# A change to a kernel

A Trainium2 kernel in raw Bass for eight cores. Each change is traced through the code before it is run; then its result is given, and at the end why.

## The inputs

From the reference program:

~~~python
kernel_name = 'mk_recurrent_d1_jaxref_1024_2796e7'
def setup_inputs(seed: int = 0):
    np.random.seed(seed)
    _w = jnp.asarray
    def _L0_attn_setup():
        import jax, jax.numpy as jnp
        import numpy as np
        PALACE_N = 64
        PALACE_BLOCK = 8
        def _palace_base():
            pid = jnp.arange(PALACE_N) // PALACE_BLOCK
            intra = pid[:, None] == pid[None, :]
            return jnp.where(intra, 1.0, 0.5).astype(jnp.float32)
        def _get_mask(T, inter_palace_weight):
            base = _palace_base()
            ii = jnp.arange(T) % PALACE_N
            base_T = base[ii[:, None], ii[None, :]]
            intra = (base_T == 1.0).astype(jnp.float32)
            inter = (base_T < 1.0).astype(jnp.float32)
            return intra + jax.nn.sigmoid(inter_palace_weight) * inter
        key = jax.random.key(seed)
        ks = jax.random.split(key, 5)
        B, T, D = (4, 2048, 1024)
        x = jax.random.normal(ks[0], (B, T, D), dtype=jnp.float32)
        s = 1.0 / np.sqrt(D)
        Wq = jax.random.normal(ks[1], (D, D), dtype=jnp.float32) * s
        Wk = jax.random.normal(ks[2], (D, D), dtype=jnp.float32) * s
        Wv = jax.random.normal(ks[3], (D, D), dtype=jnp.float32) * s
        inter_palace_weight = jnp.float32(0.1)
        return {'x': x, 'Wq': Wq, 'Wk': Wk, 'Wv': Wv, 'inter_palace_weight': inter_palace_weight}
    _L0_attn_in = _L0_attn_setup()
    def _L0_ffn_setup():
        import jax, jax.numpy as jnp
        import numpy as np
        EPS = 1e-05
        def _quantize(W):
            gamma = jnp.mean(jnp.abs(W))
            return jnp.clip(jnp.round(W / (gamma + EPS)), -1.0, 1.0)
        key = jax.random.key(seed)
        k_x, k_w1, k_b1, k_w2, k_b2 = jax.random.split(key, 5)
        n_embd = 1024
        d_ff = 4 * n_embd
        B, S = (4, 4096)
        bound1 = 1.0 / np.sqrt(n_embd)
        bound2 = 1.0 / np.sqrt(d_ff)
        x = jax.random.normal(k_x, (B, S, n_embd), dtype=jnp.float32)
        W1 = jax.random.uniform(k_w1, (d_ff, n_embd), jnp.float32, -bound1, bound1)
        b1 = jax.random.uniform(k_b1, (d_ff,), jnp.float32, -bound1, bound1)
        W2 = jax.random.uniform(k_w2, (n_embd, d_ff), jnp.float32, -bound2, bound2)
        b2 = jax.random.uniform(k_b2, (n_embd,), jnp.float32, -bound2, bound2)
        return {'x': x, 'W1': W1, 'b1': b1, 'W2': W2, 'b2': b2}
    _L0_ffn_in = _L0_ffn_setup()
    _d = {
        "L0_attn_x": _L0_attn_in["x"],
        "L0_attn_Wq": _L0_attn_in["Wq"],
        "L0_attn_Wk": _L0_attn_in["Wk"],
        "L0_attn_Wv": _L0_attn_in["Wv"],
        "L0_attn_inter_palace_weight": _L0_attn_in["inter_palace_weight"],
        "L0_ffn_W1": _L0_ffn_in["W1"],
        "L0_ffn_b1": _L0_ffn_in["b1"],
        "L0_ffn_W2": _L0_ffn_in["W2"],
        "L0_ffn_b2": _L0_ffn_in["b2"],
    }
    _x0 = _d["L0_attn_x"]
    _d["L0_attn_x"] = jax.random.normal(jax.random.fold_in(jax.random.key(seed), 1), (8, 2048, 1024), dtype=_x0.dtype)
    del _x0
    return _d
~~~

## The kernel

This version passes the check below.

~~~python
import contextlib
import numpy as np
import concourse.bass as bass
import concourse.mybir as mybir
from concourse.bass_utils import run_bass_kernel_spmd
F32 = mybir.dt.float32
BF16 = mybir.dt.bfloat16
AF = mybir.ActivationFunctionType
ALU = mybir.AluOpType
AX = mybir.AxisListType
T, D, F = 2048, 1024, 4096
H, HD = 16, 64
HP = H // 2
DC = D // 128
KC = T // 128
TS = T // 512
NQ = 4
FCQ = F // NQ // 128
NITP = HP * TS
NGR = NITP * KC // 2
NGAM = F * D // (128 * 2048)
ARENA = 206816
XR = 4
PR = 3
AR = 3
QR = 4
SR = 3
GR = 3
ER = 8
RR = 24
PRE = [("K", 0, 0), ("Q", 0), ("K", 0, 1), ("K", 0, 2), ("K", 0, 3)]
FFN = []
for _q in range(NQ):
    FFN += [("F1", _q, fc, ts) for fc in range(FCQ) for ts in range(TS)]
    FFN += [("F2", _q, dc, ts) for dc in range(DC) for ts in range(TS)]
F_OF = {u: i for i, u in enumerate(FFN)}
THR_AT = (20, 56)
FFN_FROM = 24
def build_slots():
    slot = [None] * NGR
    for i in range(1, NITP):
        slot[8 * i - 3] = ("Q", i)
    for hp in range(1, HP):
        for ts, back in enumerate((16, 13, 10, 7)):
            slot[32 * hp - back] = ("K", hp, ts)
    free = [g for g in range(NGR) if slot[g] is None]
    vs = [("V", tc) for tc in range(KC)]
    fs = list(FFN)
    for g in free:
        if vs:
            slot[g] = vs.pop(0)
        elif g >= FFN_FROM:
            slot[g] = fs.pop(0)
    return slot, fs
def den_at(g):
    return g // 8 - 1 if g >= 10 and g % 8 == 2 else None
SLOT, TAIL = build_slots()
RING = list(PRE)
for _g in range(NGR):
    if den_at(_g) is not None:
        RING.append(("D", den_at(_g)))
    if _g in THR_AT:
        RING.append(("THR", THR_AT.index(_g)))
    if SLOT[_g] is not None:
        RING.append(SLOT[_g])
UNITS = [u for u in RING if u[0] != "D"] + TAIL
NPRE = len(PRE)
U_OF = {u: i for i, u in enumerate(UNITS)}
LASTF2 = [("F2", NQ - 1, dc, ts) for dc in range(DC) for ts in range(TS)]
RBANKS = (5, 6, 7)
TBANKS = (0, 1, 2, 3, 5, 6, 7, 4)
BANK = {u: RBANKS[n % 3] for n, u in enumerate(RING)}
BANK.update({u: TBANKS[n % 8] for n, u in enumerate(TAIL)})
PREV = {u: RING[n - 3] for n, u in enumerate(RING) if n >= 3}
for _n, _u in enumerate(TAIL):
    if _n >= 8:
        PREV[_u] = TAIL[_n - 8]
    elif BANK[_u] in RBANKS:
        PREV[_u] = [u for u in RING if BANK[u] == BANK[_u]][-1]
UPPER = {u: n for n, u in enumerate([u for u in RING[NPRE:] if u[0] != "THR"])}
ON_ACT = {u for u in TAIL if u[0] == "F1"} | set(LASTF2)
for _g in range(NGR):
    if SLOT[_g] is not None and SLOT[_g][0] == "V":
        ON_ACT.add(SLOT[_g])
    if SLOT[_g] is not None and SLOT[_g][0] == "F1" and _g % 8 not in (1, 2) and (_g < THR_AT[1] or SLOT[_g][3] % 2 == 1):
        ON_ACT.add(SLOT[_g])
EV_AT = {}
_n = [0, 0]
for _u in UNITS:
    _n[_u in ON_ACT] += 1
    EV_AT[_u] = _n[_u in ON_ACT]
GAM_AT = {}
for _i in range(2 * NGAM):
    GAM_AT.setdefault((5 * _i) // 8, []).append(_i)
for _i in range(2 * NGAM):
    _g = 21 + (9 * _i) // 8
    GAM_AT.setdefault(_g + (_g % 8 == 0), []).append(2 * NGAM + _i)
NQZ = len(FFN) // 4
def below_at(g):
    return block_at(g, 1)
def above_at(g):
    return block_at(g, 3)
def block_at(g, part):
    if g in (THR_AT[0] + 2, THR_AT[0] + 4):
        return (g - THR_AT[0]) // 2 - 1
    if g < 2 or g % 8 == 0:
        return None
    n = block_after(SLOT[g - 2], part)
    return block_after(SLOT[g - 3], part) if n is None and g % 8 == 1 else n
def block_after(u, part):
    if u in F_OF and F_OF[u] % 4 == part and F_OF[u] // 4 + 2 < NQZ:
        return F_OF[u] // 4 + 2
    return None
STAGE = []
for _g in range(NGR + 2):
    STAGE += [("gam", i // 2) for i in GAM_AT.get(_g, []) if i % 2 == 0]
    if below_at(_g) is not None:
        STAGE.append(("qz", below_at(_g)))
for _u in TAIL:
    if block_after(_u, 1) is not None:
        STAGE.append(("qz", block_after(_u, 1)))
assert len(STAGE) == 2 * NGAM + NQZ
assert [g for g in range(NGR + 2) if below_at(g) == 8][0] > THR_AT[1] + 2
def perm_for(t):
    pid = (np.arange(t) % 64) // 8
    return np.argsort(pid, kind="stable")
def build_nc():
    nc = bass.Bass("TRN2", target_bir_lowering=False)
    xP = nc.dram_tensor("xP", [T, D], F32, kind="ExternalInput").ap()
    xT = nc.dram_tensor("xT", [D, T], F32, kind="ExternalInput").ap()
    wqd = nc.dram_tensor("wqb", [HP * 128, DC * 128], F32, kind="ExternalInput").ap()
    wkd = nc.dram_tensor("wkb", [HP * 128, DC * 128], F32, kind="ExternalInput").ap()
    wvd = nc.dram_tensor("wvb", [2 * 128, DC * 512], F32, kind="ExternalInput").ap()
    w1d = nc.dram_tensor("w1b", [F, D], F32, kind="ExternalInput").ap()
    w2d = nc.dram_tensor("w2b", [F, D], F32, kind="ExternalInput").ap()
    b1d = nc.dram_tensor("b1r", [128, F // 128], F32, kind="ExternalInput").ap()
    b2d = nc.dram_tensor("b2r", [128, DC], F32, kind="ExternalInput").ap()
    ipwd = nc.dram_tensor("ipw", [128, 1], F32, kind="ExternalInput").ap()
    idd = nc.dram_tensor("ident", [128, 128], BF16, kind="ExternalInput").ap()
    outT = nc.dram_tensor("outT", [D, T], F32, kind="ExternalOutput").ap()
    arena = nc.alloc_sbuf_tensor("arena", [128, ARENA], mybir.dt.uint8).ap()
    def at(off, cols, dtype):
        return arena[0:128, off:off + cols * (2 if dtype == BF16 else 4)].bitcast(dtype)
    vt = at(2 * T, HP * KC * 128, BF16)
    s_of = [at(2 * T * p, T, BF16) for p in range(HP)]
    o = 2 * T + 2 * HP * KC * 128
    o_xn = o
    xn = at(o, DC * T, BF16)
    o += 2 * DC * T
    o_att = o
    qb = [at(o + 2048 * i, 1024, BF16) for i in range(2)]
    o += 4096
    kb = [at(o + 2 * T * i, T, BF16) for i in range(2)]
    o += 4 * T
    pt = [at(o + 4096 * i, 2048, BF16) for i in range(PR)]
    o += 4096 * PR
    aq = [at(o + 2048 * i, 1024, BF16) for i in range(AR)]
    o += 2048 * AR
    odd, even = at(o, 1024, BF16), at(o + 2048, 1024, BF16)
    o += 4096
    wq = at(o, 1024, BF16)
    wk = at(o + 2048, 1024, BF16)
    o += 4096
    un = [at(o + 1024 * i, 512, BF16) for i in range(2)]
    lnd = at(o + 2048, 512, F32)
    rcp = at(o + 4096, 512, BF16)
    o += 5120
    o_xr = o_att + 2048 * (ER + 4)
    xr = [at(o_xr + 2048 * i if i < 8 else o_xn + 2048 * (i - 8), 512, F32) for i in range(RR)]
    assert o_xr + 2048 * 8 <= o
    ot = [at(o_att + 2048 * i, 512, F32) for i in range(ER)]
    cb = [at(o_att + 2048 * (ER + i), 512, F32) for i in range(3)]
    gb = [at(o_att + 2048 * (ER + 3) + 1024 * i, 512, BF16) for i in range(2)]
    assert o_att + 2048 * (ER + 4) <= o
    o_y = o
    y = at(o, DC * T, BF16)
    o += 2 * DC * T
    o_h = o
    h = at(o, FCQ * T, BF16)
    o += 2 * FCQ * T
    gam = [at(o_y + 8192 * i, 2048, F32) for i in range(GR)]
    wv = [at(o_h + 20480, DC * 512, BF16), at(o_y + 8192 * GR, DC * 512, BF16)]
    xs = [at(o_h + 4096 * i, 1024, F32) for i in range(XR)]
    xh = [at(o_h + 16384 + 2048 * i, 1024, BF16) for i in range(2)]
    stg = [at(o + 4096 * i, 1024, F32) for i in range(SR)]
    o += 4096 * SR
    wz = [at(o + 2048 * i, 1024, BF16) for i in range(QR)]
    o += 2048 * QR
    ident = at(o, 128, BF16)
    o += 256
    b1r = at(o, F // 128, F32)
    o += 128
    b2r = at(o, DC, F32)
    o += 32
    gred = at(o, 4 * NGAM, F32)
    o += 256
    gsum = [at(o + 32 * i, 1, F32) for i in range(2)]
    thr = [at(o + 64 + 32 * i, 1, F32) for i in range(2)]
    thrn = [at(o + 128 + 32 * i, 1, F32) for i in range(2)]
    o += 192
    onesf = at(o, 128, F32)
    o += 512
    ipwt, sge, sgp, sig, epsT = [at(o + 32 * i, 1, F32) for i in range(5)]
    o += 160
    bst = [at(o + 64 * i, 12, F32) for i in range(2)]
    o += 128
    bmv = [at(o + 32 * i, 2, F32) for i in range(2)]
    lnv = [at(o + 64 + 32 * i, 1, F32) for i in range(2)]
    rsd = [at(o + 128 + 32 * i, 1, F32) for i in range(2)]
    o += 192
    ones = at(o, 64, BF16)
    o += 128
    assert o <= ARENA, o
    PS = nc.alloc_psum_tensor("PS", [128, 4096], F32).ap()
    PSh = PS.bitcast(BF16)
    def bank(i):
        return PS[:, 512 * i:512 * (i + 1)]
    def v_heads(half, kc):
        return vt.rearrange("p (h k c) -> p h k c", h=HP, k=KC)[:, 4 * half:4 * half + 4, kc, :]
    es = contextlib.ExitStack()
    def sem(name):
        return es.enter_context(nc.semaphore(name))
    d_id, d_b1, d_b2, d_ipw = sem("d_id"), sem("d_b1"), sem("d_b2"), sem("d_ipw")
    d_x = [sem(f"d_x{i}") for i in range(XR)]
    d_wv = [sem(f"d_wv{i}") for i in range(2)]
    d_wq, d_wk = sem("d_wq"), sem("d_wk")
    d_gam = [sem(f"d_gam{i}") for i in range(GR)]
    d_stg = [sem(f"d_stg{i}") for i in range(SR)]
    d_xr = [sem(f"d_xr{i}") for i in range(RR)]
    d_out = [sem(f"d_out{i}") for i in range(ER)]
    p_tr, p_v, p_u, p_pv, p_d = sem("p_tr"), sem("p_v"), sem("p_u"), sem("p_pv"), sem("p_d")
    p_s = [sem("p_sa"), sem("p_sb")]
    p_hu, p_hpv = sem("p_hu"), sem("p_hpv")
    a_sg, a_lnv, a_rs, a_xn, a_v = sem("a_sg"), sem("a_lnv"), sem("a_rs"), sem("a_xn"), sem("a_v")
    a_exp, a_ln, a_rc, a_u = sem("a_exp"), sem("a_ln"), sem("a_rc"), sem("a_u")
    v_c, v_sg, v_st, v_mv, v_xh = sem("v_c"), sem("v_sg"), sem("v_st"), sem("v_mv"), sem("v_xh")
    v_u, v_n, v_s, v_t = sem("v_u"), sem("v_n"), sem("v_s"), sem("v_t")
    v_f, v_q = sem("v_f"), sem("v_q")
    v_gam, v_gs, v_thr, v_lt, v_qz = sem("v_gam"), sem("v_gs"), sem("v_thr"), sem("v_lt"), sem("v_qz")
    v_cb, v_o = sem("v_cb"), sem("v_o")
    def wait_out_of_psum(e, units):
        on_v = [EV_AT[u] for u in units if u not in ON_ACT]
        on_a = [EV_AT[u] for u in units if u in ON_ACT]
        if on_v:
            e.wait_ge(v_u, max(on_v))
        if on_a:
            e.wait_ge(a_u, max(on_a))
    def sync_program(e):
        for tc in range(KC):
            if tc >= XR:
                e.wait_ge(v_xh, tc - XR + 1)
            e.dma_start(out=xs[tc % XR][:], in_=xP[tc * 128:(tc + 1) * 128, :]).then_inc(d_x[tc % XR], 16)
            if tc == 0:
                e.dma_start(out=ident[:], in_=idd[:]).then_inc(d_id, 16)
            if tc == XR - 1:
                e.dma_start(out=ipwt[:], in_=ipwd[:]).then_inc(d_ipw, 16)
                e.dma_start(out=b1r[:], in_=b1d[:]).then_inc(d_b1, 16)
                e.dma_start(out=b2r[:], in_=b2d[:]).then_inc(d_b2, 16)
        for kind, i in STAGE:
            if kind == "gam":
                src = (w1d if i < NGAM else w2d)[256 * (i % NGAM):256 * (i % NGAM + 1), :]
                if i >= GR:
                    e.wait_ge(v_gam, 2 * (i - GR + 1))
                e.dma_start(out=gam[i % GR][:], in_=src.rearrange("(b p) n -> p b n", p=128)
                            ).then_inc(d_gam[i % GR], 16)
            else:
                qi, j = i // 16, i % 16
                row = (qi * 8 + j % 8) * 128
                if i >= SR:
                    e.wait_ge(v_qz, i - SR + 1)
                e.dma_start(out=stg[i % SR][:], in_=(w1d if j < 8 else w2d)[row:row + 128, :]
                            ).then_inc(d_stg[i % SR], 16)
    def gpsimd_program(e):
        e.wait_ge(d_x[0], 16)
        e.dma_start(out=wv[0][:], in_=wvd[0:128, :]).then_inc(d_wv[0], 16)
        e.dma_start(out=wk[:], in_=wkd[0:128, :]).then_inc(d_wk, 16)
        e.dma_start(out=wq[:], in_=wqd[0:128, :]).then_inc(d_wq, 16)
        e.wait_ge(v_xh, KC - 4)
        e.dma_start(out=wv[1][:], in_=wvd[128:256, :]).then_inc(d_wv[1], 16)
        for hp in range(1, HP):
            e.wait_ge(p_u, U_OF[("K", hp - 1, TS - 1)] + 1)
            e.dma_start(out=wk[:], in_=wkd[hp * 128:(hp + 1) * 128, :]).then_inc(d_wk, 16)
            e.wait_ge(p_u, U_OF[("Q", hp * TS - 1)] + 1)
            e.dma_start(out=wq[:], in_=wqd[hp * 128:(hp + 1) * 128, :]).then_inc(d_wq, 16)
        e.wait_ge(v_s, NITP)
        for i, u in enumerate(LASTF2):
            dc, ts = u[2], u[3]
            if i == ER:
                e.wait_ge(p_u, U_OF[("F1", NQ - 1, FCQ - 1, TS - 1)] + 1)
            if i >= RR:
                e.wait_ge(v_o, i - RR + 1)
            e.dma_start(out=xr[i % RR][:], in_=xT[dc * 128:(dc + 1) * 128, ts * 512:(ts + 1) * 512]
                        ).then_inc(d_xr[i % RR], 16)
    def tensor_program(e):
        def eight(out, stationary, moving, first=True):
            for c in range(8):
                mm = e.matmul(out, stationary[:, c * 128:(c + 1) * 128], moving[c],
                              start=(first and c == 0), stop=(c == 7))
            mm.then_inc(p_u, 1)
        def eight_half(r, u, stationary, moving):
            rows = slice(64 * r, 64 * r + 64)
            for c in range(8):
                for m in range(2):
                    mm = e.matmul(bank(BANK[u])[64 * m:64 * m + 64, :], stationary[c][rows, 64 * m:64 * m + 64],
                                  moving[c][rows, :], start=(r == 0 and c == 0), stop=(r == 1 and c == 7),
                                  tile_position=(64 * r, 64 * m))
                if c == 7:
                    mm.then_inc(p_u if r == 1 else p_hu, 1)
                yield c == 7
        def wait_for_bank(u):
            if u in PREV:
                if PREV[u][0] == "D":
                    e.wait_ge(a_ln, PREV[u][1] + 1)
                else:
                    wait_out_of_psum(e, [PREV[u]])
        def wait_for_operands(u):
            if u[0] == "K":
                if u[2] == 0:
                    e.wait_ge(d_wk, 16 * (u[1] + 1))
            elif u[0] == "Q":
                if u[1] % TS == 0:
                    e.wait_ge(d_wq, 16 * (u[1] // TS + 1))
            elif u[0] == "V":
                if u[1] == 0:
                    e.wait_ge(d_wv[1], 16)
            else:
                if u[3] == 0:
                    e.wait_ge(v_qz, F_OF[u] // 4 + 1)
                if u[0] == "F2" and u[2] == 0:
                    wait_out_of_psum(e, [("F1", u[1], fc, u[3]) for fc in range(FCQ)])
        def slices(src, ts):
            return [src[:, c * T + ts * 512:c * T + (ts + 1) * 512] for c in range(8)]
        def stationary_of(u):
            return wk if u[0] == "K" else wq if u[0] == "Q" else wz[F_OF[u] // 4 % QR]
        def moving_of(u):
            if u[0] == "K":
                return slices(xn, u[2])
            if u[0] == "Q":
                return slices(xn, u[1] % TS)
            return slices(xn if u[0] == "F1" else h, u[3])
        def unit(u):
            out = bank(BANK[u])
            wait_for_bank(u)
            wait_for_operands(u)
            last = u[0] == "F2" and u[1] == NQ - 1
            if last:
                dc, ts = u[2], u[3]
                wait_out_of_psum(e, [("F2", NQ - 2, dc, ts)])
                e.matmul(out, ident[:], y[:, dc * T + ts * 512:dc * T + (ts + 1) * 512], start=True, stop=False)
            eight(out, stationary_of(u), moving_of(u), first=not last)
        def unit_half(r, u):
            if r == 0:
                wait_for_bank(u)
                wait_for_operands(u)
            else:
                e.wait_ge(p_hu, UPPER[u] + 1)
            if u[0] == "V":
                yield from eight_half(r, u, [xn[:, c * T + u[1] * 128:c * T + (u[1] + 1) * 128] for c in range(8)],
                                      [wv[1][:, c * 512:(c + 1) * 512] for c in range(8)])
            else:
                w = stationary_of(u)
                yield from eight_half(r, u, [w[:, c * 128:(c + 1) * 128] for c in range(8)], moving_of(u))
        def threshold(u):
            wait_for_bank(u)
            e.wait_ge(v_gs, u[1] + 1)
            e.matmul(bank(BANK[u])[:, 0:1], onesf[:], gsum[u[1]][:], start=True, stop=True).then_inc(p_u, 1)
            yield True
        def transposes(tc):
            e.wait_ge(v_xh, tc + 1)
            if tc >= 2:
                e.wait_ge(a_xn, tc - 1)
            for c in range(DC):
                mm = e.transpose(PSh[:, 1024 * (tc % 2) + 128 * c:1024 * (tc % 2) + 128 * (c + 1)],
                                 xh[tc % 2][:, c * 128:(c + 1) * 128], ident[:])
            mm.then_inc(p_tr, 1)
        def v_first(tc):
            e.wait_ge(a_xn, tc + 1)
            if tc >= 2:
                e.wait_ge(a_v, tc - 1)
            for c in range(DC):
                mm = e.matmul(bank(2 + tc % 2), xn[:, c * T + tc * 128:c * T + (tc + 1) * 128],
                              wv[0][:, c * 512:(c + 1) * 512], start=(c == 0), stop=(c == DC - 1))
            mm.then_inc(p_v, 1)
        e.wait_ge(d_id, 16)
        for tc in range(KC):
            transposes(tc)
            if tc == 1:
                e.wait_ge(d_wv[0], 16)
            if tc >= 1:
                v_first(tc - 1)
            if tc >= 4 and tc % 4 == 0:
                unit(("K", 0, tc // 4 - 1))
                if tc == 4:
                    unit(("Q", 0))
        v_first(KC - 1)
        unit(("K", 0, TS - 1))
        def scores(r, g):
            itp, j = g // 8, g % 8
            hp, qs = itp // TS, itp % TS
            rows = slice(64 * r, 64 * r + 64)
            if r == 0:
                if g == 0:
                    e.wait_ge(a_xn, KC)
                    e.wait_ge(a_v, KC)
                if j == 0:
                    wait_out_of_psum(e, [("Q", itp)])
                if j % 2 == 0 and qs == 0:
                    wait_out_of_psum(e, [("K", hp, j // 2)])
            if g >= 1:
                e.wait_ge(a_exp, 2 * g - 1 + r)
            if j // 2 != qs:
                rhs = qb[itp % 2][rows, 256:768]
            elif j % 2 == 0:
                rhs = qb[itp % 2].rearrange("p (b s c) -> p b s c", b=2, s=2)[rows, :, 0, :]
            else:
                rhs = qb[itp % 2].rearrange("p (b s c) -> p b s c", b=2, s=2)[rows, :, 1, :]
            for k in range(2):
                for m in range(2):
                    col = (2 * j + k) * 128 + 64 * m
                    mm = e.matmul(bank(2 * r + k)[64 * m:64 * m + 64, :], kb[hp % 2][rows, col:col + 64], rhs,
                                  start=True, stop=True, tile_position=(64 * r, 64 * m))
                if k == 1:
                    mm.then_inc(p_s[r], 1)
                yield False
        def pv(r, g):
            itp, j = g // 8, g % 8
            hp = itp // TS
            rows = slice(64 * r, 64 * r + 64)
            if r == 0:
                if j == 0 and itp >= 1:
                    e.wait_ge(v_n, itp)
                if g == HP // 2 * TS * 8:
                    wait_out_of_psum(e, [("V", tc) for tc in range(KC)])
                if g >= 1:
                    e.wait_ge(p_pv, 2 * g)
                e.wait_ge(a_exp, 2 * g + 2)
            else:
                e.wait_ge(p_hpv, g + 1)
            for k in range(2):
                kc = 2 * j + k
                for hh in range(2):
                    col = 128 * (hp * KC + kc) + 64 * hh
                    mm = e.matmul(bank(4)[64 * hh:64 * hh + 64, :], vt[rows, col:col + 64],
                                  pt[g % PR][rows, 1024 * k + 512 * hh:1024 * k + 512 * hh + 512],
                                  start=(r == 0 and kc == 0), stop=(r == 1 and kc == KC - 1),
                                  tile_position=(64 * r, 64 * hh))
                if r == 1:
                    mm.then_inc(p_pv, 1)
                elif k == 1:
                    mm.then_inc(p_hpv, 1)
                yield False
        def den(r, itp):
            u = ("D", itp)
            rows = slice(64 * r, 64 * r + 64)
            if r == 0:
                wait_for_bank(u)
                e.wait_ge(v_q, 2 * itp + 2)
            else:
                e.wait_ge(p_hu, UPPER[u] + 1)
            for k in range(2):
                for hh in range(2):
                    mm = e.matmul(bank(BANK[u])[64 * hh:64 * hh + 64, :], ones[rows, :],
                                  aq[(2 * itp + k) % AR][rows, 512 * hh:512 * hh + 512],
                                  start=(r == 0 and k == 0), stop=(r == 1 and k == 1), tile_position=(64 * r, 64 * hh))
                if k == 1:
                    mm.then_inc(p_d if r == 1 else p_hu, 1)
                yield k == 1
        def last_den(k):
            n = 2 * (NITP - 1) + k
            if k == 0:
                e.wait_ge(v_n, NITP)
                e.wait_ge(v_q, n + 2)
            for q in range(4):
                mm = e.matmul(bank(4)[32 * q:32 * q + 32, :], ones[:, 0:32],
                              aq[n % AR][:, 512 * (q // 2):512 * (q // 2) + 512],
                              start=(k == 0), stop=(k == 1), tile_position=(0, 32 * q))
            if k == 1:
                mm.then_inc(p_d, 1)
        def upper(w):
            if den_at(w) is not None:
                yield from den(0, den_at(w))
            if w >= 2:
                yield from pv(0, w - 2)
            if w < NGR:
                yield from scores(0, w)
                if SLOT[w] is not None:
                    yield from unit_half(0, SLOT[w])
        def lower_scores(w):
            if 1 <= w <= NGR:
                yield from scores(1, w - 1)
        def lower_pv(w):
            if w >= 2:
                yield from pv(1, w - 2)
        def lower_ring():
            for u in RING[NPRE:]:
                if u[0] == "D":
                    yield from den(1, u[1])
                elif u[0] == "THR":
                    yield from threshold(u)
                else:
                    yield from unit_half(1, u)
        e.wait_ge(v_c, 3)
        ring = lower_ring()
        ended = []
        taken = 0
        inside = False
        now = 0
        for w in range(NGR + 2):
            first = 2 if den_at(w) is not None else 0
            if w in THR_AT:
                ended.append(now)
            up, low, p = upper(w), lower_scores(w), 0
            while True:
                end = next(up, None)
                if end is None and p >= first + 8:
                    break
                if end:
                    ended.append(now)
                if p == first + 6:
                    low = lower_pv(w)
                if p < 2 or first + 6 <= p < first + 8:
                    next(low, None)
                elif inside or (taken < len(ended) and now > ended[taken] + 2):
                    inside = not next(ring)
                    taken += not inside
                p, now = p + 1, now + 1
        for end in ring:
            pass
        for n, u in enumerate(TAIL):
            if n == 0:
                e.wait_ge(a_exp, 2 * NGR)
            if n == 3:
                for k in range(2):
                    last_den(k)
            if n == 7:
                e.wait_ge(a_ln, NITP)
            unit(u)
    def scalar_program(e):
        def to_xn(tc):
            e.wait_ge(p_tr, tc + 1)
            e.activation(out=xn.rearrange("p (c t) -> p c t", c=DC)[:, :, tc * 128:(tc + 1) * 128],
                         in_=PSh[:, 1024 * (tc % 2):1024 * (tc % 2 + 1)].rearrange("p (c t) -> p c t", c=DC),
                         func=AF.Copy).then_inc(a_xn, 1)
        def to_vt(tc):
            e.wait_ge(p_v, tc + 1)
            e.activation(out=v_heads(0, tc), in_=bank(2 + tc % 2).rearrange("p (h c) -> p h c", h=4),
                         func=AF.Copy).then_inc(a_v, 1)
        e.wait_ge(v_c, 1)
        for tc in range(KC):
            e.wait_ge(v_mv, tc + 1)
            e.activation(out=lnv[tc % 2][:], in_=bmv[tc % 2][:, 1:2], func=AF.Ln,
                         bias=epsT[:, 0:1]).then_inc(a_lnv, 1)
            e.wait_ge(a_lnv, tc + 1)
            if tc >= 2:
                e.wait_ge(v_xh, tc - 1)
            e.activation(out=rsd[tc % 2][:], in_=lnv[tc % 2][:], func=AF.Exp, scale=-0.5).then_inc(a_rs, 1)
            if tc >= 1:
                to_xn(tc - 1)
            if tc >= 2:
                to_vt(tc - 2)
            if tc == XR:
                e.wait_ge(d_ipw, 16)
                e.activation(out=sge[:], in_=ipwt[:], func=AF.Exp, scale=-1.0).then_inc(a_sg, 1)
        to_xn(KC - 1)
        to_vt(KC - 2)
        to_vt(KC - 1)
        def exps(r, g):
            e.wait_ge(p_s[r], g + 1)
            if r == 0 and g >= PR:
                e.wait_ge(p_pv, 2 * (g - PR) + 2)
                e.wait_ge(v_t, g - PR + 1)
            e.activation(out=pt[g % PR].rearrange("p (k h c) -> p k h c", k=2, h=2)[:, :, r, :],
                         in_=PS[:, 1024 * r:1024 * r + 1024].rearrange("p (k c) -> p k c", k=2), func=AF.Exp,
                         scale=0.125, bias=-4.0).then_inc(a_exp, 1)
        def ln_den(itp):
            e.wait_ge(p_d, itp + 1)
            e.activation(out=lnd[:], in_=bank(4 if itp == NITP - 1 else BANK[("D", itp)]),
                         func=AF.Ln).then_inc(a_ln, 1)
        def recip(itp):
            e.wait_ge(a_ln, itp + 1)
            if itp >= 1:
                e.wait_ge(v_s, itp)
            e.activation(out=rcp[:], in_=lnd[:], func=AF.Exp, scale=-1.0).then_inc(a_rc, 1)
        def out_of_psum(u):
            e.wait_ge(p_u, U_OF[u] + 1)
            src = bank(BANK[u])
            if u[0] == "V":
                e.activation(out=v_heads(1, u[1]), in_=src.rearrange("p (h c) -> p h c", h=4),
                             func=AF.Copy).then_inc(a_u, 1)
            else:
                qi, fc, ts = u[1], u[2], u[3]
                if EV_AT[u] == KC + 1:
                    e.wait_ge(d_b1, 16)
                e.activation(out=h[:, fc * T + ts * 512:fc * T + (ts + 1) * 512], in_=src, func=AF.Relu,
                             bias=b1r[:, qi * FCQ + fc:qi * FCQ + fc + 1]).then_inc(a_u, 1)
        for g in range(NGR + 2):
            if 1 <= g <= NGR:
                exps(1, g - 1)
            if g < NGR:
                exps(0, g)
            if g >= 2 and SLOT[g - 2] in ON_ACT:
                out_of_psum(SLOT[g - 2])
            if g >= 11 and g % 8 == 3:
                ln_den(g // 8 - 1)
            if g >= 12 and g % 8 == 4:
                recip(g // 8 - 1)
        ln_den(NITP - 1)
        recip(NITP - 1)
        def send(n):
            dc, ts = LASTF2[n][2], LASTF2[n][3]
            e.wait_ge(v_o, n + 1)
            e.dma_start(out=outT[dc * 128:(dc + 1) * 128, ts * 512:(ts + 1) * 512],
                        in_=ot[n % ER][:]).then_inc(d_out[n % ER], 16)
        for u in TAIL:
            if u[0] == "F1":
                out_of_psum(u)
            elif u in ON_ACT:
                n = LASTF2.index(u)
                e.wait_ge(p_u, U_OF[u] + 1)
                if n >= 2:
                    e.wait_ge(v_cb, n - 1)
                else:
                    e.wait_ge(v_s, NITP)
                e.activation(out=gb[n % 2][:], in_=bank(BANK[u]), func=AF.Silu).then_inc(a_u, 1)
                if n >= 3:
                    send(n - 3)
        for n in range(len(LASTF2) - 3, len(LASTF2)):
            send(n)
        for i in range(ER):
            e.wait_ge(d_out[i], 16 * (len(LASTF2) // ER))
    def vector_program(e):
        e.memset(epsT[:], 1e-5).then_inc(v_c, 1)
        e.memset(ones[:], 1.0).then_inc(v_c, 1)
        e.memset(onesf[:], 1.0).then_inc(v_c, 1)
        def stats(tc):
            e.wait_ge(d_x[tc % XR], 16 * (tc // XR + 1))
            for i in range(2):
                e.bn_stats(out=bst[tc % 2][:, 6 * i:6 * i + 6],
                           in_=xs[tc % XR][:, 512 * i:512 * i + 512]).then_inc(v_st, 1)
            e.wait_ge(v_st, 2 * tc + 2)
            if tc >= 2:
                e.wait_ge(a_lnv, tc - 1)
            e.bn_aggr(out=bmv[tc % 2][:], in_=bst[tc % 2][:]).then_inc(v_mv, 1)
        def normalise(tc):
            e.wait_ge(a_rs, tc + 1)
            e.wait_ge(v_mv, tc + 1)
            if tc >= 2:
                e.wait_ge(p_tr, tc - 1)
            e.tensor_scalar(out=xh[tc % 2][:], in0=xs[tc % XR][:], scalar1=bmv[tc % 2][:, 0:1],
                            scalar2=rsd[tc % 2][:, 0:1], op0=ALU.subtract, op1=ALU.mult).then_inc(v_xh, 1)
        def out_of_psum(u):
            i = U_OF[u]
            src = bank(BANK[u])
            e.wait_ge(p_u, i + 1)
            if u[0] == "K":
                hp, ts = u[1], u[2]
                if hp >= 2:
                    e.wait_ge(p_s[1], (hp - 1) * TS * 8)
                e.tensor_copy(out=kb[hp % 2][:, ts * 512:(ts + 1) * 512], in_=src).then_inc(v_u, 1)
            elif u[0] == "Q":
                itp = u[1]
                if itp == 0:
                    e.wait_ge(v_sg, 2)
                if itp >= 2:
                    e.wait_ge(p_s[1], (itp - 1) * 8)
                e.tensor_single_scalar(out=qb[itp % 2][:, 256:768], in_=src, scalar=sig[:, 0:1], op=ALU.mult)
                e.tensor_copy(out=qb[itp % 2].rearrange("p (a c) -> p a c", a=4)[:, 0:4:3, :],
                              in_=src.rearrange("p (a c) -> p a c", a=2)).then_inc(v_u, 1)
            elif u[0] == "THR":
                k = u[1]
                e.tensor_scalar(out=thr[k][:], in0=src[:, 0:1], scalar1=0.5 / (D * F), scalar2=0.5e-5,
                                op0=ALU.mult, op1=ALU.add).then_inc(v_u, 1)
                e.wait_ge(v_u, EV_AT[u])
                e.tensor_single_scalar(out=thrn[k][:], in_=thr[k][:], scalar=-1.0, op=ALU.mult).then_inc(v_thr, 1)
            elif u[0] == "F1":
                qi, fc, ts = u[1], u[2], u[3]
                if F_OF[u] == 0:
                    e.wait_ge(d_b1, 16)
                e.tensor_scalar(out=h[:, fc * T + ts * 512:fc * T + (ts + 1) * 512], in0=src,
                                scalar1=b1r[:, qi * FCQ + fc:qi * FCQ + fc + 1], scalar2=0.0,
                                op0=ALU.add, op1=ALU.max).then_inc(v_u, 1)
            else:
                qi, dc, ts = u[1], u[2], u[3]
                yt = y[:, dc * T + ts * 512:dc * T + (ts + 1) * 512]
                if qi == 0:
                    if (dc, ts) == (0, 0):
                        e.wait_ge(d_b2, 16)
                    e.tensor_single_scalar(out=yt, in_=src, scalar=b2r[:, dc:dc + 1], op=ALU.add).then_inc(v_u, 1)
                else:
                    e.wait_ge(v_u, EV_AT[("F2", qi - 1, dc, ts)])
                    e.tensor_tensor(out=yt, in0=yt, in1=src, op=ALU.add).then_inc(v_u, 1)
        def absolute_sum(i):
            n = i // 2
            e.wait_ge(d_gam[n % GR], 16 * (n // GR + 1))
            e.tensor_reduce(out=gred[:, i:i + 1], in_=gam[n % GR][:, 1024 * (i % 2):1024 * (i % 2) + 1024],
                            axis=AX.X, op=ALU.add, apply_absolute_value=True).then_inc(v_gam, 1)
            if i % (2 * NGAM) == 2 * NGAM - 1:
                k = i // (2 * NGAM)
                e.wait_ge(v_gam, i + 1)
                e.tensor_reduce(out=gsum[k][:], in_=gred[:, 2 * k * NGAM:2 * (k + 1) * NGAM], axis=AX.X,
                                op=ALU.add).then_inc(v_gs, 1)
        def below(n):
            k = n // 8 % 2
            e.wait_ge(v_thr, k + 1)
            e.wait_ge(d_stg[n % SR], 16 * (n // SR + 1))
            if n >= QR:
                e.wait_ge(p_u, U_OF[FFN[4 * (n - QR) + 3]] + 1)
            e.tensor_single_scalar(out=wz[n % QR][:], in_=stg[n % SR][:], scalar=thrn[k][:, 0:1],
                                   op=ALU.is_lt).then_inc(v_lt, 1)
        def above(n):
            k = n // 8 % 2
            e.wait_ge(v_lt, n + 1)
            e.scalar_tensor_tensor(out=wz[n % QR][:], in0=stg[n % SR][:], scalar=thr[k][:, 0:1], in1=wz[n % QR][:],
                                   op0=ALU.is_gt, op1=ALU.subtract).then_inc(v_qz, 1)
        def numerators(itp):
            e.wait_ge(p_pv, (itp + 1) * KC)
            e.tensor_copy(out=un[itp % 2][:], in_=bank(4)).then_inc(v_n, 1)
        def tile_sum(g):
            m = g // 4
            e.wait_ge(a_exp, 2 * g + 2)
            if g % 4 == 0:
                out = aq[m % AR]
                if m >= AR:
                    e.wait_ge(p_d, (m - AR) // 2 + 1)
            elif g % 4 == 2:
                out = even
                if m >= 1:
                    e.wait_ge(v_q, m)
            else:
                out = odd
                if g >= 3:
                    e.wait_ge(v_f, g // 2)
            e.tensor_tensor(out=out[:], in0=pt[g % PR][:, 0:1024], in1=pt[g % PR][:, 1024:2048],
                            op=ALU.add).then_inc(v_t, 1)
        def two_sum(n):
            to = even if n % 2 else aq[n // 2 % AR]
            e.wait_ge(v_t, 2 * n + 2)
            e.tensor_tensor(out=to[:], in0=to[:], in1=odd[:], op=ALU.add).then_inc(v_f, 1)
        def four_sum(m):
            e.wait_ge(v_f, 2 * m + 2)
            e.tensor_tensor(out=aq[m % AR][:], in0=aq[m % AR][:], in1=even[:], op=ALU.add).then_inc(v_q, 1)
        def attended(itp):
            hp, qs = itp // TS, itp % TS
            e.wait_ge(a_rc, itp + 1)
            e.wait_ge(v_n, itp + 1)
            e.tensor_tensor(out=s_of[hp][:, qs * 512:(qs + 1) * 512], in0=un[itp % 2][:],
                            in1=rcp[:], op=ALU.mult).then_inc(v_s, 1)
        def product(n):
            dc, ts = LASTF2[n][2], LASTF2[n][3]
            e.wait_ge(a_u, EV_AT[LASTF2[n]])
            if n == 0:
                e.wait_ge(v_s, NITP)
            if n >= 3:
                e.wait_ge(v_o, n - 2)
            e.tensor_tensor(out=cb[n % 3][:], in0=gb[n % 2][:], in1=s_of[dc][:, ts * 512:(ts + 1) * 512],
                            op=ALU.mult).then_inc(v_cb, 1)
        def result(n):
            e.wait_ge(d_xr[n % RR], 16 * (n // RR + 1))
            if n >= ER:
                e.wait_ge(d_out[n % ER], 16 * (n // ER))
            e.wait_ge(v_cb, n + 1)
            e.tensor_tensor(out=ot[n % ER][:], in0=cb[n % 3][:], in1=xr[n % RR][:], op=ALU.add).then_inc(v_o, 1)
        stats(0)
        for tc in range(KC):
            if tc + 1 < KC:
                stats(tc + 1)
            normalise(tc)
            if tc == XR + 1:
                e.wait_ge(a_sg, 1)
                e.tensor_single_scalar(out=sgp[:], in_=sge[:], scalar=1.0, op=ALU.add).then_inc(v_sg, 1)
                e.wait_ge(v_sg, 1)
                e.reciprocal(out=sig[:], in_=sgp[:]).then_inc(v_sg, 1)
            if tc >= 6 and tc % 4 == 2:
                out_of_psum(("K", 0, tc // 4 - 1))
                if tc == 6:
                    out_of_psum(("Q", 0))
        out_of_psum(("K", 0, TS - 1))
        for g in range(NGR + 2):
            if g - 2 in THR_AT:
                out_of_psum(("THR", THR_AT.index(g - 2)))
            if g >= 2 and SLOT[g - 2] is not None and SLOT[g - 2] not in ON_ACT:
                out_of_psum(SLOT[g - 2])
            if g >= 5 and g % 4 == 1:
                four_sum(g // 4 - 1)
            if g >= 9 and g % 8 == 1:
                numerators(g // 8 - 1)
            if g >= 13 and g % 8 == 5:
                attended(g // 8 - 1)
            if 1 <= g <= NGR:
                tile_sum(g - 1)
            if 2 <= g <= NGR and g % 2 == 0:
                two_sum(g // 2 - 1)
            if below_at(g) is not None:
                below(below_at(g))
            if above_at(g) is not None:
                above(above_at(g))
            for i in GAM_AT.get(g, []):
                absolute_sum(i)
        for n, u in enumerate(TAIL):
            if n == 7:
                attended(NITP - 1)
            if u not in ON_ACT:
                out_of_psum(u)
            elif u[0] == "F2":
                n = LASTF2.index(u)
                product(n)
                if n >= 1:
                    result(n - 1)
            if block_after(u, 1) is not None:
                below(block_after(u, 1))
            if block_after(u, 3) is not None:
                above(block_after(u, 3))
        result(len(LASTF2) - 1)
    with nc.Block() as block:
        block.tensor(tensor_program)
        block.scalar(scalar_program)
        block.vector(vector_program)
        block.sync(sync_program)
        block.gpsimd(gpsimd_program)
    es.close()
    return nc
def _blocks(wT, rows, cols):
    k, n = wT.shape[0] // rows, wT.shape[1] // cols
    return np.ascontiguousarray(wT.reshape(k, rows, n, cols).transpose(2, 1, 0, 3)).reshape(n * rows, k * cols)
def _prep_inputs(x, Wq, Wk, Wv, ipw, W1, b1, W2, b2):
    import ml_dtypes
    perm = perm_for(T)
    wqb = _blocks(np.asarray(Wq, dtype=np.float32).T, 128, 128)
    wkb = _blocks(np.asarray(Wk, dtype=np.float32).T, 128, 128)
    wvb = _blocks(np.asarray(Wv, dtype=np.float32).T, 128, 512)
    w1b = _blocks(np.asarray(W1, dtype=np.float32).T, 128, 128)
    w2T = np.asarray(W2, dtype=np.float32).T
    w2b = np.concatenate([_blocks(w2T[q * (F // NQ):(q + 1) * (F // NQ)], 128, 128) for q in range(NQ)])
    b1r = np.ascontiguousarray(np.asarray(b1, dtype=np.float32).reshape(F // 128, 128).T)
    b2r = np.ascontiguousarray(np.asarray(b2, dtype=np.float32).reshape(D // 128, 128).T)
    ipw_ = np.full((128, 1), np.asarray(ipw, dtype=np.float32).reshape(()), dtype=np.float32)
    ident = np.eye(128, dtype=ml_dtypes.bfloat16)
    x = np.asarray(x, dtype=np.float32)
    in_maps = []
    for c in range(x.shape[0]):
        xP = np.ascontiguousarray(x[c][perm])
        in_maps.append({"xP": xP, "xT": np.ascontiguousarray(xP.T), "wqb": wqb, "wkb": wkb, "wvb": wvb,
                        "w1b": w1b, "w2b": w2b, "b1r": b1r, "b2r": b2r, "ipw": ipw_, "ident": ident})
    return in_maps, perm
def kernel(L0_attn_x, L0_attn_Wq, L0_attn_Wk, L0_attn_Wv, L0_attn_inter_palace_weight,
           L0_ffn_W1, L0_ffn_b1, L0_ffn_W2, L0_ffn_b2):
    in_maps, perm = _prep_inputs(L0_attn_x, L0_attn_Wq, L0_attn_Wk, L0_attn_Wv,
                                 L0_attn_inter_palace_weight, L0_ffn_W1, L0_ffn_b1,
                                 L0_ffn_W2, L0_ffn_b2)
    nc = build_nc()
    B = len(in_maps)
    res = run_bass_kernel_spmd(nc, in_maps, core_ids=list(range(B)))
    out = np.empty((B, T, D), dtype=np.float32)
    for c in range(B):
        out[c][perm] = np.asarray(res.results[c]["outT"]).T
    return out
~~~

## The check

Each version is built for the chip and then run in the instruction-level simulator with its race detector on. The run must end, and the outputs must be finite and agree with the reference within bounds. A version can fail by a data race, a semaphore race, a deadlock, NaN or inf, wrong values, a read of memory that it has not written, or a refusal by the build. The simulator fills memory that was never written with NaN and refuses most reads of bytes that still belong to an earlier tile. The race detector takes semaphore waits and drains, with what follows from them, as order. Queue order serves between TensorE's matmuls and transposes, except in the row-tile case below; on another engine it does not order a compute instruction's write after an earlier compute instruction's read, whatever the distance. It also counts as data races, when nothing orders them, two engines on one PSUM bank and 32-partition quadrant, reads included; two matmuls from different row tiles of one tiling mode into one bank and quadrant; and two Pool instructions in which different Q7 cores both read or both write the same 16 partitions, the cores being counted from each operand's start partition. A wait on an engine's compute instruction covers its earlier compute instructions. Most reads of SBUF or PSUM bytes last written under another tensor's name are refused, padding included.

## Change 1, to the kernel above

~~~diff
--- before.py
+++ after.py
@@ -98,8 +98,6 @@
 NQZ = len(FFN) // 4
 def below_at(g):
     return block_at(g, 1)
-def above_at(g):
-    return block_at(g, 3)
 def block_at(g, part):
     if g in (THR_AT[0] + 2, THR_AT[0] + 4):
         return (g - THR_AT[0]) // 2 - 1
@@ -120,6 +118,12 @@
     if block_after(_u, 1) is not None:
         STAGE.append(("qz", block_after(_u, 1)))
 assert len(STAGE) == 2 * NGAM + NQZ
+NPOOL = min(block_after(u, 1) for u in TAIL if block_after(u, 1) is not None)
+BEHIND = [(U_OF[("THR", n // 8)] if n < 4 else max(U_OF[FFN[4 * (n - QR) + 3]], U_OF[("THR", n // 8 % 2)]), "qz", n)
+          for n in range(NPOOL)]
+BEHIND += [(U_OF[("K", hp - 1, TS - 1)], "wk", hp) for hp in range(1, HP)]
+BEHIND += [(U_OF[("Q", hp * TS - 1)], "wq", hp) for hp in range(1, HP)]
+BEHIND.sort()
 assert [g for g in range(NGR + 2) if below_at(g) == 8][0] > THR_AT[1] + 2
 def perm_for(t):
     pid = (np.arange(t) % 64) // 8
@@ -200,6 +204,8 @@
     o += 192
     onesf = at(o, 128, F32)
     o += 512
+    low = at(o, 512, BF16)
+    o += 1024
     ipwt, sge, sgp, sig, epsT = [at(o + 32 * i, 1, F32) for i in range(5)]
     o += 160
     bst = [at(o + 64 * i, 12, F32) for i in range(2)]
@@ -236,8 +242,14 @@
     v_c, v_sg, v_st, v_mv, v_xh = sem("v_c"), sem("v_sg"), sem("v_st"), sem("v_mv"), sem("v_xh")
     v_u, v_n, v_s, v_t = sem("v_u"), sem("v_n"), sem("v_s"), sem("v_t")
     v_f, v_q = sem("v_f"), sem("v_q")
+    g_lt, g_qz = sem("g_lt"), sem("g_qz")
     v_gam, v_gs, v_thr, v_lt, v_qz = sem("v_gam"), sem("v_gs"), sem("v_thr"), sem("v_lt"), sem("v_qz")
     v_cb, v_o = sem("v_cb"), sem("v_o")
+    def wait_quantised(e, n):
+        if n < NPOOL:
+            e.wait_ge(g_qz, 2 * n + 2)
+        else:
+            e.wait_ge(v_qz, n - NPOOL + 1)
     def wait_out_of_psum(e, units):
         on_v = [EV_AT[u] for u in units if u not in ON_ACT]
         on_a = [EV_AT[u] for u in units if u in ON_ACT]
@@ -267,7 +279,7 @@
                 qi, j = i // 16, i % 16
                 row = (qi * 8 + j % 8) * 128
                 if i >= SR:
-                    e.wait_ge(v_qz, i - SR + 1)
+                    wait_quantised(e, i - SR)
                 e.dma_start(out=stg[i % SR][:], in_=(w1d if j < 8 else w2d)[row:row + 128, :]
                             ).then_inc(d_stg[i % SR], 16)
     def gpsimd_program(e):
@@ -277,11 +289,32 @@
         e.dma_start(out=wq[:], in_=wqd[0:128, :]).then_inc(d_wq, 16)
         e.wait_ge(v_xh, KC - 4)
         e.dma_start(out=wv[1][:], in_=wvd[128:256, :]).then_inc(d_wv[1], 16)
-        for hp in range(1, HP):
-            e.wait_ge(p_u, U_OF[("K", hp - 1, TS - 1)] + 1)
-            e.dma_start(out=wk[:], in_=wkd[hp * 128:(hp + 1) * 128, :]).then_inc(d_wk, 16)
-            e.wait_ge(p_u, U_OF[("Q", hp * TS - 1)] + 1)
-            e.dma_start(out=wq[:], in_=wqd[hp * 128:(hp + 1) * 128, :]).then_inc(d_wq, 16)
+        def quantise(n):
+            k = n // 8 % 2
+            e.wait_ge(v_thr, k + 1)
+            e.wait_ge(d_stg[n % SR], 16 * (n // SR + 1))
+            if n >= QR:
+                e.wait_ge(p_u, U_OF[FFN[4 * (n - QR) + 3]] + 1)
+            for i in range(2):
+                if n >= 1 or i == 1:
+                    e.wait_ge(g_qz, 2 * n + i)
+                half = slice(512 * i, 512 * i + 512)
+                e.tensor_single_scalar(out=low[:], in_=stg[n % SR][:, half], scalar=thrn[k][:, 0:1],
+                                       op=ALU.is_lt).then_inc(g_lt, 1)
+                e.tensor_single_scalar(out=wz[n % QR][:, half], in_=stg[n % SR][:, half], scalar=thr[k][:, 0:1],
+                                       op=ALU.is_gt).then_inc(g_lt, 1)
+                e.wait_ge(g_lt, 4 * n + 2 * i + 2)
+                e.tensor_tensor(out=wz[n % QR][:, half], in0=wz[n % QR][:, half], in1=low[:],
+                                op=ALU.subtract).then_inc(g_qz, 1)
+        for behind, kind, i in BEHIND:
+            if kind == "qz":
+                quantise(i)
+            elif kind == "wk":
+                e.wait_ge(p_u, U_OF[("K", i - 1, TS - 1)] + 1)
+                e.dma_start(out=wk[:], in_=wkd[i * 128:(i + 1) * 128, :]).then_inc(d_wk, 16)
+            else:
+                e.wait_ge(p_u, U_OF[("Q", i * TS - 1)] + 1)
+                e.dma_start(out=wq[:], in_=wqd[i * 128:(i + 1) * 128, :]).then_inc(d_wq, 16)
         e.wait_ge(v_s, NITP)
         for i, u in enumerate(LASTF2):
             dc, ts = u[2], u[3]
@@ -325,7 +358,7 @@
                     e.wait_ge(d_wv[1], 16)
             else:
                 if u[3] == 0:
-                    e.wait_ge(v_qz, F_OF[u] // 4 + 1)
+                    wait_quantised(e, F_OF[u] // 4)
                 if u[0] == "F2" and u[2] == 0:
                     wait_out_of_psum(e, [("F1", u[1], fc, u[3]) for fc in range(FCQ)])
         def slices(src, ts):
@@ -709,7 +742,7 @@
                                    op=ALU.is_lt).then_inc(v_lt, 1)
         def above(n):
             k = n // 8 % 2
-            e.wait_ge(v_lt, n + 1)
+            e.wait_ge(v_lt, n - NPOOL + 1)
             e.scalar_tensor_tensor(out=wz[n % QR][:], in0=stg[n % SR][:], scalar=thr[k][:, 0:1], in1=wz[n % QR][:],
                                    op0=ALU.is_gt, op1=ALU.subtract).then_inc(v_qz, 1)
         def numerators(itp):
@@ -790,10 +823,6 @@
                 tile_sum(g - 1)
             if 2 <= g <= NGR and g % 2 == 0:
                 two_sum(g // 2 - 1)
-            if below_at(g) is not None:
-                below(below_at(g))
-            if above_at(g) is not None:
-                above(above_at(g))
             for i in GAM_AT.get(g, []):
                 absolute_sum(i)
         for n, u in enumerate(TAIL):
~~~

### Trace

**Step 1. The hunks in order.**
- `above_at` is removed. `below_at` and `block_after` stay.
- `NPOOL` is the lowest block that the tail's part-1 units quantise. `BEHIND` is a sorted Pool work list of quantise, `wk` and `wq` items.
- `low` is a new 512-column bf16 buffer of 1024 bytes.
- `g_lt` and `g_qz` are new semaphores, and `wait_quantised` picks `g_qz` or `v_qz`.
- The sync program's `stg` reuse wait becomes `wait_quantised(e, i - SR)`.
- The Pool program gains `quantise` and takes its weight loads from `BEHIND`.
- The TensorE operand wait becomes `wait_quantised(e, F_OF[u] // 4)`.
- In vector `above`, the `v_lt` wait becomes `n - NPOOL + 1`.
- The vector main loop loses its `below` and `above` calls. The tail loop is unchanged.

**Step 2. Space.** Through `y` and `h` the offset reaches 179200. `stg` gives 191488, `wz` 199680, `ident` through `gred` 200352, the thresholds 200544, and `onesf` 201056. `low` takes it to 202080, and the small tiles to 202688. This is below 206816.

**Step 3. Where the tail starts.** Q takes 31 slots (8i-3) and K takes 28 (32hp-16, -13, -10, -7), with residues mod 8 of 5 against 0, 3, 6, 1, so they are distinct. That leaves 256-59=197 free. Below g=24, the occupied slots are 5, 13, 21, 16, 19 and 22, so 18 are free. V uses 16 of them, and 20 and 23 stay empty. From 24 on, 179 are free, all filled with FFN units 0..178. The tail is FFN[179..255], 77 units. The first index with remainder 1 is 181, so `NPOOL` = 181//4+2 = 47. Pool handles blocks 0..46, and the vector tail's `below` handles 47..63. The staging list still has 64 qz entries: 0,1 by the special case, 2..46 from units 1..177, then 47..63.

**Step 4. Pool arithmetic inside one block.** For n=0, half 0 waits for nothing on `g_qz`. It issues two compares (`g_lt` 1, 2), waits `g_lt>=2`, and subtracts (`g_qz` 1). Half 1 waits `g_qz>=1`, so `low` is not overwritten before its reader ends, and then waits `g_lt>=4`. For n=46, half 1: `g_lt>=4*46+4=188`, and the total is 4*47=188. The final `g_qz` is 94 = 2*46+2. The value is (w>thr)-(w<-thr), as before. All operands are SBUF, start at partition 0 and span 128 partitions, so each core stays in its own partitions. The Trainium skill's GPSIMD page warns that consecutive Pool instructions are no barrier; the explicit waits stand between the dependent ones anyway.

**Step 5. Pool against other engines for blocks 0..45.** `thr` and `thrn` are covered by `v_thr>=k+1`, whose increment is on the second write. The DMA into `stg` is covered by `d_stg`. Reuse of `stg` by block i waits `g_qz>=2(i-3)+2`, the last subtract of block i-3, which covers its compares. Reuse of `wz` waits `p_u` for unit 4(n-4)+3, the last reader. TensorE waits `g_qz>=2n+2`. These close.

**Step 6. Can the Pool queue deadlock?** Blocks 0..3 sort at THR0 (g=20), ahead of `wq` for hp=1, which is behind Q3 at g=21 and is needed by Q4 at g=29. Block 3's load follows gam 21 in the staging order, and that load waits `v_gam>=38`, meaning absolute_sum 37. That sum sits at g = 21+45//8 = 26. Vector at g=26 needs `a_exp` 52, so TensorE near w=26, before w=29. Unit 0 at g=24 needs only block 0. So `wq` arrives in time, though late. Block 7 is staged at g=52, and its preceding gam loads look back about six groups, to 46. Block 8 is behind THR1 at g=56, and staging for it comes at g=60, after the last sum at g=55. A middle item, `wq` for hp=2, is behind Q7 at g=53 and needed at g=61. Each item waits only for units at or before its sort key. No cycle appears.

**Step 7. The removed vector calls.** Removed `below` calls were for blocks 0..46. Which blocks did the removed `above` calls cover? The main loop reached g=257, so SLOT[255] = unit 178. The last unit with remainder 3 there is 175, giving block 43+2=45. Block 46's `above` belongs to unit 179, the first tail unit.

The tail still has:
`if block_after(u, 3) is not None: above(block_after(u, 3))`.
For TAIL[0], F_OF is 179, 179%4=3, and 179//4+2=46<64, so `above(46)` is called. Block 46 is below `NPOOL`, so Pool quantises it as well. Nothing in the tail loop filters by `NPOOL`.

**Step 8. What orders above(46)?** Its only own wait is `v_lt >= 46-47+1 = 0`, which holds at once. It reads `stg[46%3]` = `stg[1]` and `wz[46%4]` = `wz[2]`, and writes `wz[2]`.

Pool's `quantise(46)` writes and reads `wz[2]` in two halves, after `p_u` for unit 171 and `d_stg[1]`. Vector just before has run `out_of_psum(("F2",2,4,3))`, which waits `p_u` for unit 179. That unit uses block 44, so it implies only `g_qz>=90`. Block 46 is needed first by unit 184, later. No vector wait names `g_qz`, and no chain reaches 94. So Pool's writes of `wz[2]` and vector's write of `wz[2]` have no order in either direction.

**Step 9. Other uses of the same bytes.** The DMA of block 46 into `stg[1]` is not waited for by vector here. The DMA of block 49 into `stg[1]` waits `g_qz>=94`, which says nothing about vector's read. TensorE units 184..187 read `wz[2]` after `g_qz>=94` only, also unordered with vector's write. Values may go wrong too: on a finished block, (w>thr) minus the ternary value drops the positive weights.

**Step 10. The counter.** `above(46)` raises `v_qz` to 1, so `wait_quantised(e, 47)`, asking for 1, passes before `above(47)` ends. TensorE can then read `wz[3]` during vector's writes. All increments of `v_qz` come from vector in queue order, so this is a shifted count and shows up as a further data race. The count ends at 18 where 17 are wanted, and no wait starves.

**Step 11. Weighing.** Space, the Pool counts, sorting and earlier handoffs hold. The stray `above(46)` is unconditional, and its accesses to `wz[2]` and `stg[1]` are unordered with Pool, DMA and TensorE on every schedule. Wrong values would follow from it, but the race detector meets the unordered accesses first. The forecast is a data race.

Verdict before the run: it fails with a data race (chance of passing: 3 in 100).

### Result

The version failed with a data race.

~~~text
RaceCondition: Single-core race (core 0)
READ(arena) without proper synchronization with prior op WRITE(arena) that updates d_stg1 to 272, but this READ only waited on d_stg1 >= 240. The prior op is SDMA packets on HWDGE queue of SP (qSPDynamicHW) engines 0,1,2,3,4,5,6,7,8,9,10,11,12,13,14,15 (#101 on engine 0).
Prior Instruction I-20616 :  SP DMACopy out=[dt.float32@arena_set+45824:[[51704, 128], [1, 1024]]] in=[dt.float32@w1b_set+3276800:[[1024, 128], [1, 1024]]] queue=qSPDynamicHW mode=Copy oob_is_err=True cce_op=AluOpType.bypass single_packet=False ant_dge_precooked=True  update:S[d_stg1]+=16
Current Instruction I-20069 : DVE TensorScalarPtr out=[dt.bfloat16@arena_set+97792:[[103408, 128], [1, 1024]]] in=[dt.float32@arena_set+45824:[[51704, 128], [1, 1024]], dt.float32@arena_set+50112:[[51704, 128], [1, 1]], dt.bfloat16@arena_set+97792:[[103408, 128], [1, 1024]]] op0=AluOpType.is_gt reverse0=False op1=AluOpType.subtract reverse1=False apply_transpose=False is_tensor_scalar_addr=False is_scalar_tensor_tensor=True is_tensor_tensor_scan=False negate_second_output=False  update:S[v_qz]++1
~~~

## Trying a fix

Steps 7 to 9 found it: the DVE read is the stray `above(46)` in `stg[1]`. The SP write raising `d_stg1` to 272 is block 49's load; the wait for 240 covers only block 43. The tail must skip blocks below `NPOOL`.

~~~diff
--- before.py
+++ after.py
@@ -838,5 +838,5 @@
             if block_after(u, 1) is not None:
                 below(block_after(u, 1))
-            if block_after(u, 3) is not None:
+            if block_after(u, 3) is not None and block_after(u, 3) >= NPOOL:
                 above(block_after(u, 3))
         result(len(LASTF2) - 1)
~~~

Vector now handles exactly blocks 47 to 63 and Pool 0 to 46. `v_lt` and `v_qz` both end at 17, the largest count asked for by block 63. Before `below(47)` rewrites `wz[3]`, its `p_u` wait covers unit 175, which itself waited for Pool's block 43. The remaining risk is a fault later in the tail that the race hid, but the staging, reuse and thresholds recount consistently. Chance of passing: 92 in 100.

The patched version passed the check.

The run confirms that skipping `above(46)` clears the reported race, and that no other race, deadlock or wrong value shows behind it in the simulator; the patched version was not run on a chip. The patch cures the fault: it removes a repeated step, adds no wait and gives up neither overlap nor any part of the change. A return at the top of `above` for `n < NPOOL` would serve as well. One detail of the try needs correcting: unit 175 does not itself wait for block 43. `wait_for_operands` waits only where `u[3] == 0`, which is at unit 172, and unit 175 follows it in TensorE's queue.

## Why change 1 failed

The rule is the check's own: a read needs order, one way or the other, against the DMA write of the same bytes, by semaphore waits or drains and what follows from them. Pool's wait for a load reaches vector only if vector in turn waits for something that follows it, and SP's wait on `g_qz` counts Pool's subtracts and not the vector read. Here neither orders the stray read.

Before the change, vector made block 46 itself. `below(46)` waited for its load, `above(46)` waited for `below(46)` through `v_lt`, and `v_qz` held back the next load into that buffer.

A chip is exposed too. The Trainium skill's page on the architecture calls the engines independent and unsynchronised access to the same memory a real hazard, and a late `above(46)` would corrupt `wz[2]` by the code's arithmetic (not run).

The trace in hindsight. Step 7 decided it, by taking `TAIL[0]` as unit 179 and reaching `above(46)`. Step 9 named the reported pair. Both hold. The recount agrees on `NPOOL` 47, on `g_qz` 90 implied by unit 179, and on 18 increments of `v_qz` where 17 are wanted.

The first result settles the `stg[1]` pair alone. The `wz[2]` conflict of step 8 and the early pass of `wait_quantised(e, 47)` in step 10 were not reported. The patched version has neither, because the stray call caused both. Its pass also supports, in the simulator, the absence of a cycle in step 6.

To carry over. When a two-step job on staged blocks is moved to another engine up to a cut-off, compute the first and last block of each step separately at the loop boundary, because the two steps trail different units. Check that no call left behind falls below the cut-off.
